# A change to a kernel

A Trainium2 kernel in raw Bass. Each change is traced through the code before it is run; then its result is given, and at the end why.

## The inputs

From the reference program:

~~~python
kernel_name = 'mk_decoder_postln_d1_seqx_r4_22a964'
~~~

The reference program's inputs, by name, type and shape:

~~~text
x: float32 [32, 256, 256]
ctx_1024: float32 [32, 120, 256]
L0_attn_latent_w: float32 [256, 72]
L0_attn_latent_b: float32 [72]
L0_attn_Wd_w: float32 [16, 256, 72]
L0_attn_Wd_b: float32 [16, 72]
L0_attn_out_w: float32 [1152, 256]
L0_attn_out_b: float32 [256]
L0_xattn_Wq: float32 [256, 16, 64]
L0_xattn_Wk: float32 [256, 16, 64]
L0_xattn_Wv: float32 [256, 16, 64]
L0_xattn_Wo: float32 [16, 64, 256]
L0_ffn_gate_w: float32 [16, 256]
L0_ffn_Wg: float32 [16, 512, 256]
L0_ffn_Wu: float32 [16, 512, 256]
L0_ffn_Wd: float32 [16, 256, 512]
L0_ffn_Ws_g: float32 [512, 256]
L0_ffn_Ws_u: float32 [512, 256]
L0_ffn_Ws_d: float32 [256, 512]
~~~

## The kernel

This version passes the check below. Parts that the changes do not touch are left out, as marked.

~~~python
from contextlib import ExitStack
import numpy as np
import concourse.bass as bass
from concourse import mybir
F32 = mybir.dt.float32
F32R = mybir.dt.float32r
U32 = mybir.dt.uint32
ALU = mybir.AluOpType
ACT = mybir.ActivationFunctionType
AXIS = mybir.AxisListType
P = 128
B, T, C = 32, 256, 256
H, L = 16, 72
S, DH = 120, 64
E, F = 16, 512
CAP = int(T * 2.0 / E)
KC = C // P
TT = T // P
NP = H // 2
# ... lines 20 to 22 left out
RING = 4
# ... lines 24 to 28 left out
GATHERS = B * CAP // P
N_W = 2 * KC * F + F // P * C
WD_PARTS = 4
# ... lines 32 to 34 left out
CROSS_SCALE = float(DH) ** -0.5
# ... lines 36 to 42 left out
def upto(J, g, per=1, more=0):
    return J * (BODY * per) + (per * (g + 1) + more)
def upto_seq(J, b, per=1, more=0):
    return J * (SEQS * per) + (per * (b + 1) + more)
def upto_pair(J, pr, per=1, more=0):
    return J * (SEQS // 2 * per) + (per * (pr + 1) + more)
def upto_two(J, b, per=1, more=0):
# ... lines 50 to 54 left out
def seq_exists(J, b):
    return not isinstance(J, int) or 0 <= SEQS * J + b < B
# ... lines 57 to 59 left out
    for J in range(first):
        body(J)
    with eng.bass.Fori(first, end, engines=(eng.engine,), hint_back_edge=True) as J:
        body(J)
    for J in range(end, after):
# ... lines 65 to 73 left out
class Alloc:
    def __init__(self, nc, ctx, tag):
        self.nc, self.ctx, self.tag, self.sems = nc, ctx, tag, []
        ctx.callback(self.clear)
    def sb(self, name, shape, dt=F32):
        return self.ctx.enter_context(self.nc.sbuf_tensor(f"{self.tag}_{name}", shape, dt))
    def split(self, name, shape):
        return self.sb(name + "_hi", shape, F32R), self.sb(name + "_lo", shape, F32R)
    def sem(self, name):
        self.sems.append(self.nc.alloc_semaphore(name=f"{self.tag}_{name}"))
        return self.sems[-1]
# ... lines 85 to 87 left out
def f32(ap):
    return ap.bitcast(F32)
QT = H * L // P
SA_BODY = 32
SA_BODIES = B * NP // SA_BODY
SA_GROUPS = SA_BODY // (2 * NP)
GROUP = 2 * NP
GROUPS = B // 2
def upto_slot(J, g, per=1, more=0):
    return J * (SA_BODY * per) + (per * (g + 1) + more)
def upto_group(J, c, per=1, more=0):
    return J * (SA_GROUPS * per) + (per * (c + 1) + more)
def upto_row(J, c, i, per=1, more=0):
    return J * (2 * SA_GROUPS * per) + (per * (2 * c + i + 1) + more)
def upto_tile(J, t, per=1, more=0):
# ... lines 103 to 107 left out
def pieces(j):
    out, row = [], j * P
    while row < (j + 1) * P:
        h, first = row // L, row % L
        end = min(L, first + (j + 1) * P - row)
        out.append((h, first, end, row - j * P))
        row += end - first
    return out
def moves(piece):
    _, first, end, _ = piece
    return 1 + (end > REST) + (first < REST)
TILE_MOVES = [sum(moves(piece) for piece in pieces(j)) for j in range(QT)]
def moved(J, t):
# ... lines 121 to 143 stand in the diff
        stats, meanvar = al.sb("stats", [P, 2, TT, 6]), al.sb("meanvar", [P, 2, TT, 2])
        var_eps, rstd = al.sb("var_eps", [P, 2, TT]), al.sb("rstd", [P, 2, TT])
        with ExitStack() as first:
            wd_raw = first.enter_context(nc.sbuf_tensor("sa_wd_raw", [P, KC, H * L], F32))
            lw_raw = first.enter_context(nc.sbuf_tensor("sa_lw_raw", [P, KC, P], F32))
            used = KC * (H * L + P)
            first.enter_context(nc.sbuf_tensor("sa_between", [P, (RING + 4) * 2 * 3 * P - used], F32))
# ... lines 151 to 156 left out
        x1 = al.sb("x1", [P, 2, TT, C])
        Q, SC, TR, PV, O = bank[0], bank[1:3], bank[3:5], bank[5], bank[6:8]
        def kv_bank(J, c):
            return PV if isinstance(J, int) and SA_GROUPS * J + c == 0 else Q
        lw_in, w_hi, w_lo, const = al.sem("lw_in"), al.sem("w_hi"), al.sem("w_lo"), al.sem("const")
        wd_in = [al.sem(f"wd_in{n}") for n in range(WD_PARTS)]
        owhi_done, ow_done, obias_in = al.sem("owhi_done"), al.sem("ow_done"), al.sem("obias_in")
# ... lines 164 to 170 stand in the diff
        kv_tr, kvhi_done, kv_done = al.sem("kv_tr"), al.sem("kvhi_done"), al.sem("kv_done")
        ydup_done = al.sem("ydup_done")
        q_mm, qhi_done, qlo_done = al.sem("q_mm"), al.sem("qhi_done"), al.sem("qlo_done")
        s_mm, s_read, exp_done = al.sem("s_mm"), al.sem("s_read"), al.sem("exp_done")
# ... lines 175 to 181 left out
        def wd_part(n):
            return slice(n * H * L // WD_PARTS, (n + 1) * H * L // WD_PARTS)
        KV_MM, KV_TR = 0, 1
        Q_SLOT = (2, 3, 5, 6, 8, 9, 11, 12, 14)
        X_NEXT, X_SPLIT = 3, (8, 11)
        SL, IL, TL, PL, OL = 6, 7, 8, 10, 12
# ... lines 188 to 193 stand in the diff
        def tile_at(m):
            return m // GROUP * QT + Q_SLOT.index(m % GROUP) if m % GROUP in Q_SLOT else None
        def due(J, m, at):
            return [((m - at[i]) // GROUP, i) for i in range(2) if (m - at[i]) % GROUP == 0 and group_exists(J, (m - at[i]) // GROUP)]
        block = ctx.enter_context(nc.Block())
        @block.sync
        def _(sp):
            def load_wd(n):
                sp.dma_start(wd_raw[:, :, wd_part(n)], d["wd"].rearrange("(k p) n -> p k n", p=P)[:, :, wd_part(n)]).then_inc(wd_in[n], 16)
            def load_xT(J, c):
                for i in range(2):
                    sp.dma_start(xT_raw[:, :, i], d["xT"][J * (2 * SA_GROUPS) + (2 * c + i)].rearrange("(k p) t -> p k t", p=P)).then_inc(xT_in, 16)
# ... lines 206 to 208 left out
            load_xT(0, 0)
            for n in range(WD_PARTS):
# ... lines 211 to 218 stand in the diff
                        load_xT(J, c + 1)
                    t = tile_at(m)
                    if t is not None and group_exists(J, c):
                        j = t % QT
                        need_alone(sp, qlo_done, upto_tile(J, t), spare_sp)
                        need(sp, s_mm, upto_slot(J, c * GROUP + 2 * (pieces(j)[-1][0] // 2 - RING) + 1, 2))
                        for h, lo, end, row in pieces(j):
                            n, r, hh = end - lo, h // 2 % RING, h % 2
                            sp.dma_start(f32(q[lo:end, r, hh]), f32(q_tile[row:row + n, t % 2])).then_inc(q_in[t % 2], 16)
                            if end > REST:
                                at = max(lo, REST)
                                sp.dma_start(f32(q[L + at - REST:L + end - REST, r, hh, 0]),
                                             f32(q_tile[row + at - lo:row + n, t % 2, 0])).then_inc(q_in[t % 2], 16)
                            if lo < REST:
                                to = min(end, REST)
                                sp.dma_start(f32(q[AT + lo:AT + to, r, hh, 1]), f32(q_tile[row:row + to - lo, t % 2, 0])).then_inc(q_in[t % 2], 16)
                    if isinstance(J, int) and J == 0 and OW_LOAD <= m < OW_LOAD + OW_PARTS:
                        n = m - OW_LOAD
# ... lines 237 to 243 stand in the diff
                        need(sp, o_read, upto_row(J, c, i - 2))
                        sp.dma_start(x_res[:, i], d["x"][J * (2 * SA_GROUPS) + (2 * c + i)].rearrange("(t p) c -> p t c", p=P)).then_inc(res_in[i], 16)
                    for c, i in due(J, m, X1):
# ... lines 247 to 254 stand in the diff
            pool.memset(half[:], -0.5).then_inc(const, 1)
            pool.memset(minus_low[:], -1.0).then_inc(const, 1)
            pool.memset(f32(kvT_b[:]), 0.0).then_inc(const, 1)
            pool.wait_ge(const, 4)
            pool.memset(f32(q[64:96, :, :, 1]), 0.0).then_inc(const, 1)
            pool.wait_ge(const, 5)
            pool.affine_select(out=minus_low[:], in_=minus_low[:], compare_op=ALU.is_ge, fill=0.0, base=-L,
                               pattern=[[0, 1]], channel_multiplier=1).then_inc(const, 1)
            pool.affine_select(out=mask[:, 0], in_=mask[:, 0], compare_op=ALU.is_ge, fill=MASKED, base=0,
                               pattern=[[-1, P]], channel_multiplier=1).then_inc(const, 1)
            pool.affine_select(out=mask[:, 2], in_=mask[:, 2], compare_op=ALU.is_ge, fill=MASKED, base=0,
                               pattern=[[-1, P]], channel_multiplier=1).then_inc(const, 1)
            pool.wait_ge(const, 8)
            def split_x(J, c, i):
                need(pool, xhi_done, upto_row(J, c, i))
                pool.tensor_tensor(x_lo[:, c % 2, :, i], xT_raw[:, :, i], f32(x_hi[:, c % 2, :, i]), ALU.subtract).then_inc(xlo_done, 1)
            def body(J):
                for m in range(SA_BODY):
# ... lines 273 to 282 left out
                    if slot_exists(J, g):
# ... lines 284 to 286 left out
                        pool.tensor_scalar(y_lo[AT:AT + REST, r], f32(y_hi[0:REST, r]), 1.0, 1.0, ALU.mult, ALU.mult).then_inc(ydup_done, 1)
                        need(pool, ydup_done, upto_slot(J, g))
                    c, u = m // GROUP, m % GROUP
                    if u == KV_MM and group_exists(J, c):
                        need(pool, p_done, upto_slot(J, m - IL, 2))
                        need_alone(pool, kvTa_done, upto_group(J, c), spare_pool)
                        pool.tensor_scalar(kvT_b[0:L, c], f32(kvT_a[0:L, c]), 1.0, 1.0, ALU.mult, ALU.mult).then_inc(kvTb_done, 1)
                        need(pool, kvTb_done, upto_group(J, c, 2, -1))
                        pool.tensor_tensor(kvT_b[AT:AT + REST, c], kvT[0:REST], f32(kvT_b[0:REST, c]), ALU.subtract).then_inc(kvTb_done, 1)
# ... lines 296 to 298 left out
                    for c, i in due(J, m, X1):
                        need(pool, x1_out[i], upto_group(J, c - 1, 16))
                        need_alone(pool, rstd_done, upto_row(J, c, i), spare_pool)
                        for t in range(TT):
                            pool.tensor_scalar(x1[:, i, t], res[:, i, t], meanvar[:, i, t, 0:1], rstd[:, i, t:t + 1],
                                               ALU.subtract, ALU.mult).then_inc(x1_done, 1)
                    for c, i in due(J, m, RES):
                        if isinstance(J, int) and J * SA_GROUPS + c == 0 and i == 0:
                            pool.wait_ge(obias_in, 16)
                        need(pool, res_in[i], upto_group(J, c, 16))
                        for t in range(TT):
                            pool.tensor_tensor(x_res[:, i, t], x_res[:, i, t], obias[:], ALU.add).then_inc(xres_done, 1)
                        need(pool, xres_done, upto_row(J, c, i, TT))
# ... lines 312 to 317 stand in the diff
            first_use = {KV_MM: (w_lo, 1), OL: (ow_done, OW_PARTS)} | {Q_SLOT[2 * n]: (w_lo, n + 2) for n in range(WD_PARTS)}
            def body(J):
                for m in range(SA_BODY):
                    if isinstance(J, int) and J == 0 and m in first_use:
                        pe.wait_ge(*first_use[m])
                    g = m - SL
                    if slot_exists(J, g):
# ... lines 325 to 332 left out
                        for hh in range(2):
# ... lines 334 to 338 left out
                            mm.then_inc(s_mm, 1)
# ... lines 340 to 397 left out
            over_bodies(pe, body, 1, SA_BODIES, SA_BODIES + 1)
        @block.scalar
        def _(act):
            def split_wd(n):
                act.wait_ge(wd_in[n], 16)
                act.activation(wd_hi[:, :, wd_part(n)], wd_raw[:, :, wd_part(n)], ACT.Copy).then_inc(w_hi, 1)
            def split_x(J, c, i):
# ... lines 405 to 410 stand in the diff
                split_x(0, 0, i)
            split_wd(0)
            def body(J):
                for m in range(SA_BODY):
                    c, u = m // GROUP, m % GROUP
                    if u == KV_MM and group_exists(J, c):
# ... lines 417 to 420 left out
                        act.activation(kvT[:].rearrange("p i t -> p (i t)"), kv_bank(J, c)[:], ACT.Identity, bias=lbias[:, 0:1]).then_inc(kvT_done, 1)
                        need(act, s_mm, upto_slot(J, (c - 1) * GROUP - 1, 2))
                        act.activation(kvT_a[:, c].rearrange("p i t -> p (i t)"), kv_bank(J, c)[:], ACT.Identity, bias=lbias[:, 0:1]).then_inc(kvT_done, 1)
# ... lines 424 to 439 left out
                    if slot_exists(J, g):
                        r = g % 2
                        for hh in range(2):
# ... lines 443 to 445 left out
                            act.activation(pT_hi[:, r, hh], TR[hh][:, 0:3 * P], ACT.Copy).then_inc(pThi_done, 1)
                    if u == KV_TR and group_exists(J, c):
                        need(act, kv_tr, upto_group(J, c))
                        need(act, pv_mm, upto_slot(J, (c - 1) * GROUP - 1))
                        act.activation(kv_hi[:, c].rearrange("p i t l -> p (i t l)"), kv_bank(J, c)[:], ACT.Copy).then_inc(kvhi_done, 1)
                    g = m - SL
                    if slot_exists(J, g):
                        r = g % RING
                        for hh in range(2):
                            for t in range(TT):
# ... lines 456 to 458 left out
                                act.activation(prob[:, r, hh, cols], prob[:, r, hh, cols], ACT.Exp, bias=shift[:, r, n:n + 1],
                                               scale=-1.0, accum_out=total[:, r, n:n + 1]).then_inc(exp_done, 1)
# ... lines 461 to 464 left out
                    if isinstance(J, int) and J == 0 and OW_FROM <= m < OW_FROM + OW_PARTS:
# ... lines 466 to 471 stand in the diff
            def split_wd(n):
# ... lines 473 to 478 stand in the diff
            for i in range(2):
                dve.wait_ge(xhi_done, i + 1)
                dve.tensor_tensor(x_lo[:, 0, :, i], xT_raw[:, :, i], f32(x_hi[:, 0, :, i]), ALU.subtract).then_inc(xlo_done, 1)
            split_wd(0)
            def body(J):
                for m in range(SA_BODY):
# ... lines 485 to 521 left out
                    if slot_exists(J, g):
                        r = g % 2
                        for hh in range(2):
                            need(dve, pThi_done, upto_slot(J, g, 2, hh - 1))
                            dve.tensor_tensor(pT_lo[:, r, hh], TR[hh][:, 0:3 * P], f32(pT_hi[:, r, hh]),
                                              ALU.subtract).then_inc(pTlo_done, 1)
                    if u == KV_TR and group_exists(J, c):
                        need(dve, kvhi_done, upto_group(J, c))
                        dve.tensor_tensor(kv_lo[:, c].rearrange("p i t l -> p (i t l)"), kv_bank(J, c)[:],
                                          f32(kv_hi[:, c].rearrange("p i t l -> p (i t l)")), ALU.subtract).then_inc(kv_done, 1)
# ... lines 532 to 547 left out
                    if isinstance(J, int) and J == 0 and OW_FROM <= m < OW_FROM + OW_PARTS:
                        part = slice((m - OW_FROM) * OW_COLS, (m - OW_FROM + 1) * OW_COLS)
# ... lines 550 to 569 stand in the diff
        logits = al.sb("logits", [P, SEQS, TT, E])
        best, rows_total, rows_inverse = al.sb("best", [P, SEQS * TT]), al.sb("rows_total", [P, SEQS * TT]), al.sb("rows_inverse", [P, SEQS * TT])
# ... lines 572 to 582 left out
        pT_hi, pT_lo = al.split("pT", [S, RING, 2, T])
        c_hi, c_lo = al.split("c", [P, RING, T])
        res = al.sb("res", [P, TT, C])
        stats, meanvar = al.sb("stats", [P, TT, 6]), al.sb("meanvar", [P, TT, 2])
# ... lines 587 to 606 stand in the diff
        v_mm, vhi_done, vlo_done = al.sem("v_mm"), al.sem("vhi_done"), al.sem("vlo_done")
        k_mm, khi_done, klo_done = al.sem("k_mm"), al.sem("khi_done"), al.sem("klo_done")
        q_mm, qhi_done, qlo_done = al.sem("q_mm"), al.sem("qhi_done"), al.sem("qlo_done")
        s_mm, max_done, exp_done = al.sem("s_mm"), al.sem("max_done"), al.sem("exp_done")
# ... lines 611 to 623 left out
            al.sem("spare_dve"), al.sem("spare_pool"), al.sem("spare_act"), al.sem("spare_pe"), al.sem("spare_sp"))
        QL, SL, IL, TL, CL, OL = 2, 4, 5, 6, 8, 10
# ... lines 626 to 632 stand in the diff
            u = (m - at) // BODY
            return u if (m - at) % BODY == 0 and (not isinstance(J, int) or 0 <= J + u < BODIES) else None
        def bc(ap):
            return ap.rearrange("p (n o) -> p n o", o=1).broadcast_to([P, ap.shape[1], E])
        block = ctx.enter_context(nc.Block())
        @block.sync
        def _(sp):
            def body(J):
                if isinstance(J, int) and J == BODIES:
                    sp.wait_ge(v_mm, 2 * B)
                    sp.wait_ge(k_mm, B // 2 * NP)
# ... lines 644 to 662 stand in the diff
                    if seq_exists(J, i - 3):
                        k = (i - 3) % 2
# ... lines 665 to 670 left out
            for i in range(2):
                sp.wait_ge(x2_out[i], 32 * (B // 2))
            sp.wait_ge(x2T_out, 16 * B)
        @block.gpsimd
        def _(pool):
# ... lines 676 to 683 stand in the diff
            for q in range(SEQS):
                pool.iota(first_token[:, q], pattern=[[T * SEQS, BODIES]], base=T * q, channel_multiplier=0,
                          allow_small_or_imprecise_dtypes=True).then_inc(first_done, 1)
            def body(J):
                for m in range(BODY):
# ... lines 689 to 701 left out
                    if isinstance(J, int) and J == BODIES and m == X0_IN:
                        pool.wait_ge(v_mm, 2 * B)
                        pool.wait_ge(k_mm, B // 2 * NP)
# ... lines 705 to 707 left out
                        for t in range(TILES):
                            pool.indirect_dma_start(first.x_raw[:, 0, t], None, d["x2"][0:SEQS * TILES].rearrange("b t c -> (b t) c"),
                                                    bass.IndirectOffsetOnAxis(ap=token_of[:, 0, t:t + 1], axis=0)).then_inc(first.x_in, 16)
                    if isinstance(J, int) and J == BODIES and m == W0_LO:
                        pool.wait_ge(first.hi_done, 1)
                        for part in range(N_W // 512):
                            at = slice(part * 512, part * 512 + 512)
                            pool.tensor_tensor(first.lo[:, at], first.raw[:, at], f32(first.hi[:, at]),
                                               ALU.subtract).then_inc(first.lo_done, 1)
# ... lines 717 to 723 stand in the diff
                        pe.wait_ge(*first_use[m])
                    u = group_at(J, m, SCORES)
                    if u is not None:
                        need(pe, x2Tlo_done, at_most(upto_seq(J, (m - X2T) // NP), B))
                        need_alone(pe, score_done, J + (u + 1), spare_pe)
                        for t in range(TT):
                            mm = pe.transpose(SCORES_T[:, t * P:t * P + P], score[:, t], ident[:])
                        mm.then_inc(s_tr, 1)
                    u = group_at(J, m, COLS)
                    if u is not None:
# ... lines 734 to 737 left out
                        pe.transpose(INDEX_T, index_f[:], ident[0:SEQS * E, 0:SEQS * E]).then_inc(iv_tr, 1)
# ... lines 739 to 839 left out
                    if step_exists(J, g):
# ... lines 841 to 844 left out
                        for t in range(TT):
                            tk = slice(t * P, t * P + P)
                            mm = three(pe, O[:, t * C:t * C + C], c_hi[:, r, tk], c_lo[:, r, tk], w["wo"][0][:, p], w["wo"][1][:, p],
                                       p == 0 and t == 0, p == NP - 1)
                        mm.then_inc(o_mm, 1)
# ... lines 850 to 860 stand in the diff
                        pr = m // (2 * NP)
                        need(act, c_in, upto_pair(J, pr, 32))
                        need(act, v_mm, upto_pair(J, pr - 1, 4))
                        need(act, k_mm, upto_pair(J, pr - 1, NP))
                        act.activation(cT_hi[:], cT_raw[:], ACT.Copy).then_inc(chi_done, 1)
                    if m % NP == 0 and seq_exists(J, m // NP):
                        b = m // NP
# ... lines 868 to 883 stand in the diff
                        for hh in range(2):
                            ins = act.activation(v_hi[:, b % 2, n * NP // 2:(n + 1) * NP // 2, hh * 2 * DH:hh * 2 * DH + DH],
                                                 M[0:S, :].rearrange("s (p h k) -> s p h k", h=2, k=DH)[:, :, hh], ACT.Copy)
                        ins.then_inc(vhi_done, 1)
                    g = m - QL
                    if step_exists(J, g):
# ... lines 890 to 892 left out
                        act.activation(q_hi[:, r], Q, ACT.Copy).then_inc(qhi_done, 1)
# ... lines 894 to 902 left out
                    if step_exists(J, g):
# ... lines 904 to 906 left out
                        act.activation(c_hi[:, r], CX[:, 0:T], ACT.Copy).then_inc(cxhi_done, 1)
# ... lines 908 to 913 left out
                    if m % NP == X2T % NP and seq_exists(J, (m - X2T) // NP):
# ... lines 915 to 918 left out
                        act.activation(x2T[:, 0].rearrange("p k t -> p (k t)"), XT[:], ACT.Copy).then_inc(x2Thi_done, 1)
                    if m % NP == GATE % NP and seq_exists(J, (m - GATE) // NP):
# ... lines 921 to 923 left out
                        act.activation(logits_T[:], GATE_T, ACT.Copy).then_inc(gT_done, 1)
# ... lines 925 to 938 left out
                    if isinstance(J, int) and J == BODIES and m == W0_HI:
                        act.wait_ge(first.loaded, 48)
                        act.activation(first.hi[:], first.raw[:], ACT.Copy).then_inc(first.hi_done, 1)
# ... lines 942 to 953 stand in the diff
                        need(dve, chi_done, upto_pair(J, m // (2 * NP)))
                        dve.tensor_tensor(cT_lo[:], cT_raw[:], f32(cT_hi[:]), ALU.subtract).then_inc(clo_done, 1)
                    if m % NP == 0 and seq_exists(J, m // NP):
                        b = m // NP
# ... lines 958 to 971 stand in the diff
                        for hh in range(2):
                            at = (slice(None), b % 2, slice(n * NP // 2, (n + 1) * NP // 2), slice(hh * 2 * DH, hh * 2 * DH + DH))
                            ins = dve.tensor_tensor(v_lo[at], M[0:S, :].rearrange("s (p h k) -> s p h k", h=2, k=DH)[:, :, hh],
                                                    f32(v_hi[at]), ALU.subtract)
                        ins.then_inc(vlo_done, 1)
                    if m % NP == NORM % NP and seq_exists(J, (m - NORM) // NP):
# ... lines 978 to 1099 left out
CHUNK = 512
CHUNKS = B * CAP // CHUNK
XBODY = 2 * CHUNKS
XBODIES = E // 2
TILES = CHUNK // P
WG, WU, WD = slice(0, KC * F), slice(KC * F, 2 * KC * F), slice(2 * KC * F, 2 * KC * F + FT * C)
class FirstExpert:
    def __init__(self, al):
        with ExitStack() as lent:
            self.raw = lent.enter_context(al.nc.sbuf_tensor("first_w_raw", [P, N_W], F32))
            self.hi, self.lo = (lent.enter_context(al.nc.sbuf_tensor(f"first_w_{n}", [P, N_W], F32R)) for n in ("hi", "lo"))
            self.x_raw = lent.enter_context(al.nc.sbuf_tensor("first_x_raw", [P, 2, TILES, C], F32))
        self.x_in = al.sem("first_x_in")
        self.loaded, self.hi_done, self.lo_done = al.sem("first_w_in"), al.sem("first_w_hi_done"), al.sem("first_w_lo_done")
class ExpertWeights:
    def __init__(self, al, first):
        al.sb("first", [P, 3 * N_W + 2 * TILES * C])
        self.w_raw = [first.raw, al.sb("w_raw", [P, N_W])]
        self.w_hi, self.w_lo = ([own, next_] for own, next_ in zip((first.hi, first.lo), al.split("w", [P, N_W])))
        self.w_in = [first.loaded, al.sem("w_in")]
        self.whi_done, self.wlo_done = al.sem("whi_done"), al.sem("wlo_done")
        self.shared = [(al.sb(n + "_raw", [P, k, KC * F // k]), *al.split(n, [P, k, KC * F // k]))
                       for n, k in (("sg", KC), ("su", KC), ("sd", FT))]
        self.shared_in, self.shared_hi = al.sem("shared_in"), al.sem("shared_hi")
def load_expert(sp, raw, loaded, d, e):
    for part, name, inner in ((WG, "eg", F), (WU, "eu", F), (WD, "ed", C)):
        sp.dma_start(raw[:, part].rearrange("p (k n) -> p k n", n=inner),
                     d[name][e].rearrange("(k p) n -> p k n", p=P)).then_inc(loaded, 16)
def experts(nc, bank, ident, weight_of, token_of, ahead, first, d):
    with ExitStack() as ctx:
        al = Alloc(nc, ctx, "ex")
        w_raw, w_hi, w_lo, w_in, whi_done, wlo_done = (
            ahead.w_raw, ahead.w_hi, ahead.w_lo, ahead.w_in, ahead.whi_done, ahead.wlo_done)
        tokens, to_tokens = al.sb("tokens", [P, 2, GATHERS], U32), al.sb("to_tokens", [P, 2, GATHERS], U32)
        x_raw = first.x_raw
        x_hi, x_lo = al.split("x", [P, 2, KC, CHUNK])
# ... lines 1136 to 1139 left out
        x_in = [first.x_in, al.sem("x_in1")]
# ... lines 1141 to 1156 left out
        const, shared_lo = al.sem("const"), al.sem("shared_lo")
        sx_in = [al.sem(f"sx_in{i}") for i in range(2)]
        y_out = [al.sem(f"y_out{i}") for i in range(2)]
        res_in = al.sem("res_in")
# ... lines 1161 to 1167 left out
        def starts(J, b, n=0):
            return isinstance(J, int) and 2 * J + b == n
        def n_of(J, n, per=1, more=0):
# ... lines 1171 to 1180 left out
        def _(sp):
# ... lines 1182 to 1210 left out
        def _(pool):
# ... lines 1212 to 1250 left out
        def _(pe):
# ... lines 1252 to 1334 left out
        def _(act):
            def body(J):
                for m in range(XBODY):
# ... lines 1338 to 1369 left out
                    if exists(J, n):
# ... lines 1371 to 1373 left out
                        for t in range(2):
                            j = (n % CHUNKS) * TILES + t
                            ins = act.activation(out[:, i, t], DB[0][:, t * C:t * C + C], ACT.Copy,
                                                 scale=weight_of[:, J * 2 + n // CHUNKS, j:j + 1])
# ... lines 1378 to 1401 left out
        def _(dve):
# ... lines 1403 to 1446 left out
            def shared_body(J):
                for m in range(2):
# ... lines 1449 to 1464 left out
                    if two_exists(J, b):
# ... lines 1466 to 1476 left out
                        for fp in range(FP):
                            need(dve, shhi_done, upto_two(J, b, FP, fp - FP + 1))
                            dve.tensor_tensor(h_lo[:, i, 2 * fp:2 * fp + 2, 0:T], hid[:, fp].rearrange("p (f t) -> p f t", t=T),
                                              f32(h_hi[:, i, 2 * fp:2 * fp + 2, 0:T]), ALU.subtract).then_inc(shlo_done, 1)
# ... lines 1481 to 1489 left out
def program(nc, d):
    with ExitStack() as ctx:
        al = Alloc(nc, ctx, "all")
        bank = [ctx.enter_context(nc.psum_tensor(f"bank{i}", [P, 512], F32)) for i in range(8)]
        ident = al.sb("ident", [P, P])
        token_of = al.sb("token_of", [P, E, GATHERS], U32)
        weight_of = al.sb("weight_of", [P, E, GATHERS])
        made = al.sem("made")
        with nc.Block() as block:
            @block.gpsimd
            def _(pool):
                pool.memset(ident[:], 0.0).then_inc(made, 1)
                pool.wait_ge(made, 1)
                pool.affine_select(out=ident[:], in_=ident[:], compare_op=ALU.not_equal, fill=1.0, base=0,
                                   pattern=[[-1, P]], channel_multiplier=1).then_inc(made, 1)
                pool.wait_ge(made, 2)
# ... lines 1506 to 1514 stand in the diff
def kernel(**inputs):
# ... lines 1516 to 1550 left out
~~~

## The check

Each version is built for the chip and then run in the instruction-level simulator with its race detector on. The run must end, and the outputs must be finite and agree with the reference within bounds. A version can fail by a data race, a semaphore race, a deadlock, NaN or inf, wrong values, a read of memory that it has not written, or a refusal by the build. The simulator fills memory that was never written with NaN and refuses most reads of bytes that still belong to an earlier tile.

## Change 1, to the kernel above

~~~diff
--- before.py
+++ after.py
@@ -121,23 +121,41 @@
     later, t = divmod(t, SA_GROUPS * QT)
     own = [n for k, n in enumerate(TILE_MOVES * SA_GROUPS) if k % 2 == t % 2]
     return J * (16 * sum(own)) + 16 * (later * sum(own) + sum(own[:t // 2 + 1]))
-def self_attention(nc, bank, ident, wv_raw, wv_in, d):
+CROSS = ("wv", "wk", "wq", "wo")
+class CrossAhead:
+    def __init__(self, al):
+        self.shapes = {n: [P, NP, C] if n == "wo" else [P, KC, H * DH] for n in CROSS}
+        wv_raw = al.sb("wv_raw", [P, KC * H * DH])
+        self.x_raw = al.sb("x_raw", [P, 2, TT, C])
+        self.cT_raw = al.sb("cT_raw", [P, KC, 2, S])
+        with ExitStack() as lent:
+            self.w = {n: tuple(lent.enter_context(al.nc.sbuf_tensor(f"cross_{n}_{part}", self.shapes[n], F32R)) for part in ("hi", "lo"))
+                      for n in CROSS}
+            lent.enter_context(al.nc.sbuf_tensor("cross_between", [P, 2 * T], F32))
+            self.raw = [wv_raw[:]] + [lent.enter_context(al.nc.sbuf_tensor(f"cross_{n}_raw", [P, KC * H * DH], F32))[:] for n in CROSS[1:]]
+        self.w_in = [al.sem(f"{n}_in") for n in CROSS]
+        self.w_hi, self.w_lo = al.sem("w_hi"), al.sem("w_lo")
+        self.x_in, self.c_in = [al.sem(f"x_in{i}") for i in range(2)], al.sem("c_in")
+        self.x1_out = [al.sem(f"x1_out{i}") for i in range(2)]
+    def flat(self, n):
+        return [part[:].rearrange("p k n -> p (k n)") for part in self.w[CROSS[n]]]
+def self_attention(nc, bank, ident, cross, d):
     with ExitStack() as ctx:
         al = Alloc(nc, ctx, "sa")
+        x_hi, x_lo = al.split("xT", [P, 2, KC, 2, T])
+        q_tile = al.sb("q_tile", [P, 2, 2, 2, T], F32R)
+        q = al.sb("q", [P, RING, 2, 2, 2, T], F32R)
+        kvT = al.sb("kvT", [P, 2, T])
+        kvT_a, kvT_b = al.sb("kvT_a", [P, 2, 2, T], F32R), al.sb("kvT_b", [P, 2, 2, T], F32R)
         wd_hi, wd_lo = al.split("wd", [P, KC, H * L])
         lw_hi, lw_lo = al.split("lw", [P, KC, P])
+        xT_raw = al.sb("xT_raw", [P, KC, 2, T])
         ow = al.sb("ow", [P, 2, H * C], F32R)
         qbias, lbias, obias = al.sb("qbias", [P, QT]), al.sb("lbias", [P, 1]), al.sb("obias", [P, C])
         minus_low = al.sb("minus_low", [P, 1])
         mask = al.sb("mask", [P, 3, P])
         half = al.sb("half", [P, TT])
-        xT_raw = al.sb("xT_raw", [P, KC, 2, T])
-        x_hi, x_lo = al.split("xT", [P, 2, KC, 2, T])
-        kvT = al.sb("kvT", [P, 2, T])
-        kvT_a, kvT_b = al.sb("kvT_a", [P, 2, 2, T], F32R), al.sb("kvT_b", [P, 2, 2, T], F32R)
         kv_hi, kv_lo = al.split("kv", [P, 2, 2, TT, P])
-        q_tile = al.sb("q_tile", [P, 2, 2, 2, T], F32R)
-        q = al.sb("q", [P, RING, 2, 2, 2, T], F32R)
         shift = al.sb("shift", [P, RING, 4])
         total = al.sb("total", [P, RING, 4])
         inverse = al.sb("inverse", [P, RING, 4])
@@ -164,7 +182,7 @@
         ow_in = [al.sem(f"ow_in{n}") for n in range(4)]
         xT_in = al.sem("xT_in")
         res_in = [al.sem(f"res_in{i}") for i in range(2)]
-        x1_out = [al.sem(f"x1_out{i}") for i in range(2)]
+        x1_out = cross.x1_out
         q_in = [al.sem(f"q_in{i}") for i in range(2)]
         xhi_done, xlo_done, xres_done = al.sem("xhi_done"), al.sem("xlo_done"), al.sem("xres_done")
         kvT_mm, kvT_done, kvTa_done, kvTb_done = al.sem("kvT_mm"), al.sem("kvT_done"), al.sem("kvTa_done"), al.sem("kvTb_done")
@@ -188,6 +206,7 @@
         LAST = GROUP - 2
         RES_IN, RES = (13, 14), (GROUP + 6, GROUP + 9)
         READ, STATS, RSTD, X1 = (LAST + OL + 1, LAST + OL + 2), (GROUP + 14, 2 * GROUP + 2), (GROUP + 15, 2 * GROUP + 3), (2 * GROUP + 2, 2 * GROUP + 5)
+        CROSS_SPLIT = 7
         OW_LOAD, OW_FROM, OW_PARTS = 3, 5, 4
         OW_COLS = 2 * H * C // OW_PARTS
         ow_flat, ow_raw_flat = ow[:].rearrange("p a n -> p (a n)"), ow_raw[:].rearrange("p a n -> p (a n)")
@@ -211,8 +230,19 @@
                 load_wd(n)
             sp.dma_start(obias[:], d["obias"]).then_inc(obias_in, 16)
             sp.wait_ge(const, 8)
+            def load_cross():
+                for i in range(2):
+                    sp.wait_ge(x1_out[i], 16)
+                    sp.dma_start(cross.x_raw[:, i], d["x1"][i].rearrange("(t p) c -> p t c", p=P)).then_inc(cross.x_in[i], 16)
+                    sp.dma_start(cross.cT_raw[:, :, i], d["ctxT"][i].rearrange("(k p) s -> p k s", p=P)).then_inc(cross.c_in, 16)
+                sp.wait_ge(q_mm, QT * GROUPS)
+                for n in range(1, len(CROSS)):
+                    src = d["wo"].rearrange("p (k n) -> p k n", k=NP) if CROSS[n] == "wo" else d[CROSS[n]].rearrange("(k p) n -> p k n", p=P)
+                    sp.dma_start(cross.raw[n].rearrange("p (k n) -> p k n", k=cross.shapes[CROSS[n]][1]), src).then_inc(cross.w_in[n], 16)
             def body(J):
                 for m in range(SA_BODY):
+                    if isinstance(J, int) and J == SA_BODIES and m == 0:
+                        load_cross()
                     c, u = m // GROUP, m % GROUP
                     if u == X_NEXT and group_exists(J, c + 1):
                         need(sp, xlo_done, upto_row(J, c, 1))
@@ -237,7 +267,7 @@
                         part = slice(n % 2 * (H * C // 2), (n % 2 + 1) * (H * C // 2))
                         sp.dma_start(ow_raw[:, n // 2, part], d["ow_a" if n < 2 else "ow_b"][:, part]).then_inc(ow_in[n], 16)
                     if isinstance(J, int) and J == 0 and m == OW_LOAD + OW_PARTS:
-                        sp.dma_start(wv_raw[:], d["wv"].rearrange("(k p) n -> p k n", p=P)).then_inc(wv_in, 16)
+                        sp.dma_start(cross.raw[0].rearrange("p (k n) -> p k n", k=KC), d["wv"].rearrange("(k p) n -> p k n", p=P)).then_inc(cross.w_in[0], 16)
                     for c, i in due(J, m, RES_IN):
                         if isinstance(J, int) and J == 0 and c == 0 and i == 0:
                             sp.wait_ge(ow_done, OW_PARTS)
@@ -247,8 +277,6 @@
                         need(sp, x1_done, upto_row(J, c, i, TT))
                         sp.dma_start(d["x1"][J * (2 * SA_GROUPS) + (2 * c + i)].rearrange("(t p) c -> p t c", p=P), x1[:, i]).then_inc(x1_out[i], 16)
             over_bodies(sp, body, 2, SA_BODIES - 1, SA_BODIES + 1)
-            for i in range(2):
-                sp.wait_ge(x1_out[i], 16 * GROUPS)
         @block.gpsimd
         def _(pool):
             pool.memset(mask[:], 0.0).then_inc(const, 1)
@@ -312,6 +340,10 @@
                     for c, i in due(J, m, RSTD):
                         need(pool, ve_done, upto_row(J, c, i))
                         pool.tensor_tensor(rstd[:, i], var_eps[:, i], half[:], ALU.pow).then_inc(rstd_done, 1)
+                    if isinstance(J, int) and J == SA_BODIES and m == CROSS_SPLIT + len(CROSS) - 1:
+                        hi, lo = cross.flat(len(CROSS) - 1)
+                        pool.wait_ge(cross.w_hi, len(CROSS))
+                        pool.tensor_tensor(lo, cross.raw[-1], f32(hi), ALU.subtract).then_inc(cross.w_lo, 1)
             over_bodies(pool, body, 2, SA_BODIES - 1, SA_BODIES + 1)
         @block.tensor
         def _(pe):
@@ -405,6 +437,14 @@
                 need(act, xT_in, upto_group(J, c, 32))
                 need(act, q_mm, upto_tile(J, (c - 1) * QT - 1))
                 act.activation(x_hi[:, c % 2, :, i], xT_raw[:, :, i], ACT.Copy).then_inc(xhi_done, 1)
+            def split_cross(n):
+                act.wait_ge(cross.w_in[n], 16)
+                act.wait_ge(q_mm, QT * GROUPS)
+                act.wait_ge(q_in[0], moved(0, GROUPS * QT - 2))
+                act.wait_ge(q_in[1], moved(0, GROUPS * QT - 1))
+                act.wait_ge(s_mm, 2 * B * NP)
+                act.activation(cross.flat(n)[0], cross.raw[n], ACT.Copy,
+                               scale=CROSS_SCALE if CROSS[n] == "wq" else 1.0).then_inc(cross.w_hi, 1)
             act.wait_ge(lw_in, 48)
             act.activation(lw_hi[:], lw_raw[:], ACT.Copy).then_inc(w_hi, 1)
             for i in range(2):
@@ -466,6 +506,8 @@
                         act.wait_ge(ow_in[m - OW_FROM], 16)
                         part = slice((m - OW_FROM) * OW_COLS, (m - OW_FROM + 1) * OW_COLS)
                         act.activation(ow_flat[:, part], ow_raw_flat[:, part], ACT.Copy).then_inc(owhi_done, 1)
+                    if isinstance(J, int) and J == SA_BODIES and CROSS_SPLIT <= m < CROSS_SPLIT + len(CROSS):
+                        split_cross(m - CROSS_SPLIT)
             over_bodies(act, body, 2, SA_BODIES - 1, SA_BODIES + 1)
         @block.vector
         def _(dve):
@@ -473,6 +515,11 @@
                 at = (slice(None), slice(None), wd_part(n))
                 dve.wait_ge(w_hi, n + 2)
                 dve.tensor_tensor(wd_lo[at], wd_raw[at], f32(wd_hi[at]), ALU.subtract).then_inc(w_lo, 1)
+            def split_cross(n):
+                hi, lo = cross.flat(n)
+                dve.wait_ge(cross.w_hi, n + 1)
+                dve.scalar_tensor_tensor(out=lo, in0=cross.raw[n], scalar=CROSS_SCALE if CROSS[n] == "wq" else 1.0, in1=f32(hi),
+                                         op0=ALU.mult, op1=ALU.subtract).then_inc(cross.w_lo, 1)
             dve.wait_ge(w_hi, 1)
             dve.tensor_tensor(lw_lo[:], lw_raw[:], f32(lw_hi[:]), ALU.subtract).then_inc(w_lo, 1)
             dve.wait_ge(const, 8)
@@ -550,20 +597,18 @@
                         dve.wait_ge(owhi_done, m - OW_FROM + 1)
                         dve.scalar_tensor_tensor(out=ow_flat[:, part], in0=f32(ow_flat[:, part]), scalar=minus_low[:, 0:1],
                                                  in1=ow_raw_flat[:, part], op0=ALU.mult, op1=ALU.add).then_inc(ow_done, 1)
+                    if isinstance(J, int) and J == SA_BODIES and CROSS_SPLIT <= m < CROSS_SPLIT + len(CROSS) - 1:
+                        split_cross(m - CROSS_SPLIT)
             over_bodies(dve, body, 2, SA_BODIES - 1, SA_BODIES + 1)
-def cross_attention(nc, bank, ident, weight_of, token_of, first, wv_raw, wv_in, d):
+def cross_attention(nc, bank, ident, weight_of, token_of, first, cross, d):
     with ExitStack() as ctx:
         al = Alloc(nc, ctx, "ca")
-        names = ("wv", "wq", "wk", "wo")
-        shapes = {"wq": [P, KC, H * DH], "wk": [P, KC, H * DH], "wv": [P, KC, H * DH], "wo": [P, NP, C]}
-        w = {n: al.split(n, shapes[n]) for n in ("wv", "wk")}
-        cT_raw = al.sb("cT_raw", [P, KC, 2, S])
+        al.sb("cross", [P, len(CROSS) * 2 * KC * H * DH])
+        w, x_raw, cT_raw = cross.w, cross.x_raw, cross.cT_raw
         cT_hi, cT_lo = al.split("cT", [P, KC, 2, S])
-        w |= {n: al.split(n, shapes[n]) for n in ("wq", "wo")}
         gate = al.sb("gate", [P, KC, 2, E], F32R)
         gate_raw = al.sb("gate_raw", [P, KC, E])
         half = al.sb("half", [P, TT])
-        x_raw = al.sb("x_raw", [P, 2, TT, C])
         x_res = al.sb("x_res", [P, TT, C])
         xT_hi, xT_lo = al.split("xT", [P, 2, KC, T])
         logits_T = al.sb("logits_T", [2 * E, T])
@@ -587,20 +632,14 @@
         var_eps, rstd = al.sb("var_eps", [P, TT]), al.sb("rstd", [P, TT])
         x2 = al.sb("x2", [P, 2, TT, C])
         x2T = al.sb("x2T", [P, 2, KC, T], F32R)
-        with ExitStack() as before:
-            raw = [wv_raw[:].rearrange("p k n -> p (k n)")] + [
-                before.enter_context(nc.sbuf_tensor(f"ca_{n}_raw", [P, KC * H * DH], F32))[:] for n in names[1:]]
         k_hi, k_lo = al.split("k", [P, 2, NP, 2 * S])
         v_hi, v_lo = al.split("v", [S, 2, NP, 3 * DH])
         SC, QK, TR, CX, O, XT, M = bank[0:2], *bank[2:8]
         Q, K = QK[:, 0:T], QK[:, T:T + 2 * S]
         SCORES_T, VALUE_T, INDEX_T = XT[0:SEQS * E, 0:T], XT[0:CAP, SEQS * E:2 * SEQS * E], XT[0:CAP, 0:SEQS * E]
         GATE_T, LOGITS = M[0:2 * E, 0:T], M[:, T:T + TT * 2 * E]
-        w_in = [wv_in] + [al.sem(f"{n}_in") for n in names[1:]]
-        w_hi, w_lo, const = al.sem("w_hi"), al.sem("w_lo"), al.sem("const")
-        gate_in = al.sem("gate_in")
-        x_in = [al.sem(f"x_in{i}") for i in range(2)]
-        c_in, res_in = al.sem("c_in"), al.sem("res_in")
+        const, gate_in, gatehi_done, gate_done = al.sem("const"), al.sem("gate_in"), al.sem("gatehi_done"), al.sem("gate_done")
+        x_in, c_in, res_in = cross.x_in, cross.c_in, al.sem("res_in")
         x2_out = [al.sem(f"x2_out{i}") for i in range(2)]
         chi_done, clo_done = al.sem("chi_done"), al.sem("clo_done")
         x_tr, xThi_done, xTlo_done = al.sem("x_tr"), al.sem("xThi_done"), al.sem("xTlo_done")
@@ -626,7 +665,7 @@
         NORM, X2T, GATE = 18, 20, 21
         SOFT = (SEQS - 1) * NP + GATE + 1
         SCORES, ROUNDS = SOFT + NP, CAP // 8
-        COLS = SCORES + NP + 4
+        COLS = SCORES + 2 * NP + 4
         ROUND_AT = (SCORES + 1, SCORES + NP - 1, SCORES + NP, SCORES + NP + 1)
         W0_HI, W0_LO, X0_IN = 4, 5, 8
         def group_at(J, m, at):
@@ -644,19 +683,18 @@
                     load_expert(sp, first.raw[:], first.loaded, d, 0)
                 for i in range(SEQS):
                     pr = i // 2
-                    if i % 2 == 0 and seq_exists(J, i):
+                    if isinstance(J, int) and J == 0 and i == 0:
+                        sp.dma_start(gate_raw[:], d["gate"].rearrange("(k p) e -> p k e", p=P)).then_inc(gate_in, 16)
+                    if isinstance(J, int) and J == 0 and i == 2:
+                        for k in range(2):
+                            sp.wait_ge(cross.x1_out[k], 16 * GROUPS)
+                    if i % 2 == 0 and seq_exists(J, i) and not (isinstance(J, int) and J == 0 and i == 0):
                         need(sp, clo_done, upto_pair(J, pr - 1))
                         for k in range(2):
                             sp.dma_start(cT_raw[:, :, k], d["ctxT"][J * SEQS + (i + k)].rearrange("(k p) s -> p k s", p=P)).then_inc(c_in, 16)
-                    if seq_exists(J, i):
+                    if seq_exists(J, i) and not (isinstance(J, int) and J == 0 and i < 2):
                         need(sp, x_tr, upto_seq(J, i - 2))
                         sp.dma_start(x_raw[:, i % 2], d["x1"][J * SEQS + i].rearrange("(t p) c -> p t c", p=P)).then_inc(x_in[i % 2], 16)
-                    if isinstance(J, int) and J == 0 and i < 2:
-                        for n in (1, 2) if i == 0 else (3,):
-                            src = d[names[n]].rearrange("(k p) n -> p k n", p=P) if n < 3 else d[names[n]].rearrange("p (k n) -> p k n", k=NP)
-                            sp.dma_start(raw[n].rearrange("p (k n) -> p k n", k=shapes[names[n]][1]), src).then_inc(w_in[n], 16)
-                        if i == 1:
-                            sp.dma_start(gate_raw[:], d["gate"].rearrange("(k p) e -> p k e", p=P)).then_inc(gate_in, 16)
                     if seq_exists(J, i - 2):
                         need(sp, o_read, upto_seq(J, i - 3))
                         sp.dma_start(x_res[:], d["x1"][J * SEQS + (i - 2)].rearrange("(t p) c -> p t c", p=P)).then_inc(res_in, 16)
@@ -676,8 +714,10 @@
             pool.memset(half[:], -0.5).then_inc(const, 1)
             zeros = [k_hi[0:DH, :, :, S:2 * S], k_lo[0:DH, :, :, S:2 * S], k_hi[DH:P, :, :, 0:S], k_lo[DH:P, :, :, 0:S],
                      v_hi[:, :, :, DH:2 * DH], v_lo[:, :, :, DH:2 * DH]]
-            pool.wait_ge(w_lo, len(names))
             for n, t in enumerate(zeros):
+                if n == 4:
+                    for i in range(2):
+                        pool.wait_ge(cross.x1_out[i], 16 * GROUPS)
                 pool.wait_ge(const, n + 1)
                 pool.memset(f32(t), 0.0).then_inc(const, 1)
             pool.wait_ge(const, 7)
@@ -717,7 +757,7 @@
             over_bodies(pool, body, 1, BODIES, BODIES + 1)
         @block.tensor
         def _(pe):
-            first_use = {1: (w_lo, 1), QL: (w_lo, 3), SL: (const, 7), OL: (w_lo, 5)}
+            first_use = {SL: (const, 7), GATE: (gate_done, 1)}
             def body(J):
                 for m in range(BODY):
                     if isinstance(J, int) and J == 0 and m in first_use:
@@ -850,11 +890,6 @@
             over_bodies(pe, body, 2, BODIES, BODIES + 2)
         @block.scalar
         def _(act):
-            def split(n):
-                act.wait_ge(w_in[n], 16)
-                act.activation(w[names[n]][0][:].rearrange("p k n -> p (k n)"), raw[n], ACT.Copy,
-                               scale=CROSS_SCALE if names[n] == "wq" else 1.0).then_inc(w_hi, 1)
-            split(0)
             def body(J):
                 for m in range(BODY):
                     if m % (2 * NP) == 0 and seq_exists(J, m // NP):
@@ -868,16 +903,14 @@
                         need(act, x_tr, upto_seq(J, b))
                         need(act, q_mm, upto(J, (b - 1) * NP - 1))
                         act.activation(xT_hi[:, b % 2].rearrange("p k t -> p (k t)"), XT[:], ACT.Copy).then_inc(xThi_done, 1)
-                    if isinstance(J, int) and J == 0 and m == 0:
-                        split(1)
-                        split(2)
-                    if isinstance(J, int) and J == 0 and m == 2:
-                        split(3)
+                    if isinstance(J, int) and J == 0 and m == OL:
                         act.wait_ge(gate_in, 16)
-                        act.activation(gate[:, :, 0], gate_raw[:], ACT.Copy).then_inc(w_hi, 1)
-                        act.wait_ge(w_lo, 4)
+                        act.activation(gate[:, :, 0], gate_raw[:], ACT.Copy).then_inc(gatehi_done, 1)
                     if m % NP in (1, 2) and seq_exists(J, m // NP):
                         b, n = m // NP, m % NP - 1
+                        if isinstance(J, int) and J == 0 and m == 1:
+                            for i in range(2):
+                                act.wait_ge(cross.x1_out[i], 16 * GROUPS)
                         need(act, v_mm, upto_seq(J, b, 2, n - 1))
                         if n == 0:
                             need(act, cx_mm, upto(J, (b - 1) * NP - 1))
@@ -942,12 +975,6 @@
             over_bodies(act, body, 2, BODIES, BODIES + 2)
         @block.vector
         def _(dve):
-            def split(n):
-                dve.wait_ge(w_hi, n + 1)
-                hi, lo = (t[:].rearrange("p k n -> p (k n)") for t in w[names[n]])
-                dve.scalar_tensor_tensor(out=lo, in0=raw[n], scalar=CROSS_SCALE if names[n] == "wq" else 1.0, in1=f32(hi),
-                                         op0=ALU.mult, op1=ALU.subtract).then_inc(w_lo, 1)
-            split(0)
             def body(J):
                 for m in range(BODY):
                     if m % (2 * NP) == 0 and seq_exists(J, m // NP):
@@ -958,14 +985,9 @@
                         need(dve, xThi_done, upto_seq(J, b))
                         dve.tensor_tensor(xT_lo[:, b % 2].rearrange("p k t -> p (k t)"), XT[:],
                                           f32(xT_hi[:, b % 2].rearrange("p k t -> p (k t)")), ALU.subtract).then_inc(xTlo_done, 1)
-                    if isinstance(J, int) and J == 0 and m == 0:
-                        split(1)
-                        split(2)
-                    if isinstance(J, int) and J == 0 and m == 2:
-                        split(3)
-                        dve.wait_ge(w_hi, 5)
-                        dve.tensor_tensor(gate[:, :, 1], gate_raw[:], f32(gate[:, :, 0]), ALU.subtract).then_inc(w_lo, 1)
-                        dve.wait_ge(w_lo, 4)
+                    if isinstance(J, int) and J == 0 and m == OL:
+                        dve.wait_ge(gatehi_done, 1)
+                        dve.tensor_tensor(gate[:, :, 1], gate_raw[:], f32(gate[:, :, 0]), ALU.subtract).then_inc(gate_done, 1)
                     if m % NP in (1, 2) and seq_exists(J, m // NP):
                         b, n = m // NP, m % NP - 1
                         need(dve, vhi_done, upto_seq(J, b, 2, n - 1))
@@ -1506,9 +1528,9 @@
         first = FirstExpert(al)
         with ExitStack() as attention:
             early = Alloc(nc, attention, "early")
-            wv_raw, wv_in = early.sb("wv_raw", [P, KC, H * DH]), early.sem("wv_in")
-            self_attention(nc, bank, ident, wv_raw, wv_in, d)
-            cross_attention(nc, bank, ident, weight_of, token_of, first, wv_raw, wv_in, d)
+            cross = CrossAhead(early)
+            self_attention(nc, bank, ident, cross, d)
+            cross_attention(nc, bank, ident, weight_of, token_of, first, cross, d)
         with ExitStack() as moe:
             ahead = ExpertWeights(Alloc(nc, moe, "ahead"), first)
             experts(nc, bank, ident, weight_of, token_of, ahead, first, d)
~~~

### Trace

1. The diff in order.
- `CrossAhead`: `wv_raw`, `x_raw`, `cT_raw` owned; eight `cross_*_hi/lo`, `cross_between` and three raws lent; semaphores `w_in`, `w_hi`, `w_lo`, `x_in`, `c_in`, `x1_out` in "early".
- `self_attention`: `x_hi/x_lo`, `q_tile`, `q`, `kvT`, `kvT_a/b` first, then `wd`, `lw`, `xT_raw`; `x1_out` from `cross`.
- SP: `load_cross` at J = 8, m = 0; final `x1_out` waits removed.
- ACT, DVE, Pool: `split_cross` at J = 8, m = 7 to 10.
- `cross_attention`: `w`, `x_raw`, `cT_raw` from `cross`; filler `al.sb("cross")`; raws and splits removed; new `gatehi_done`, `gate_done`; `COLS` 8 later; first loads skipped; new `x1_out` waits on SP, Pool, ACT; PE `first_use` changed.
- `program`: builds `CrossAhead(early)`.

2. Which bytes do the lent tensors share? Each weight is 2048 floats, 8 KiB. From the base after `cT_raw`, in KiB: wv_hi 0-8, wv_lo 8-16, wk_hi 16-24, wk_lo 24-32, wq_hi 32-40, wq_lo 40-48, wo_hi 48-56, wo_lo 56-64, between 64-66, wk_raw 66-74, wq_raw 74-82, wo_raw 82-90. Self attention from the same base: x_hi 0-8, x_lo 8-16, q_tile 16-24, q 24-56, kvT 56-58, kvT_a 58-62, kvT_b 62-66, wd_hi 66-75, wd_lo 75-84, lw 84-86, xT_raw 86-90. The weights lie on x, q and kvT buffers, the raws on wd, lw and xT_raw, and `ow` starts at 90, clear of both.

3. Are wd, lw and xT_raw dead when the raws land? `sp.wait_ge(q_mm, QT * GROUPS)` asks for 144 = 9 × 16. The last tile has Q_SLOT 14 of group 15. Those matmuls read wd and x_lo, so every x split from xT_raw precedes them, and the kvT matmuls reading lw precede them on PE; the Trainium skill (TensorE) says matmuls complete in program order. Closed by the q_mm wait.

4. Can this SP wait deadlock? It stands at J = 8, m = 0. The last q moves were issued at J = 7, m = 30, each after `need_alone(sp, qlo_done, ...)`. PE needs from SP only moves already issued. The last x1 stores follow `load_cross` but do not gate q_mm. No cycle.

5. Does `sp.wait_ge(x1_out[i], 16)` really mean the first store? The DMA page warns that stores in flight sharing a semaphore can fill each other's count. Pool's X1 does `need(pool, x1_out[i], upto_group(J, c - 1, 16))` before rewriting x1, and SP stores only after x1_done. So store c is issued only after store c-1 landed on that semaphore. At 16 row i of group 0 is in DRAM, which is `d["x1"][i]`. Closed.

6. Are the bytes under the weights free at m = 7? ACT waits for w_in[n], q_mm 144, both q_in totals and s_mm 2·32·8 = 512. For q_in: `moved(0, 142)` gives divmod(142, 18) = (7, 16), own[:9], all nine even entries, eight times; `moved(0, 143)` gives (7, 17), all odd entries. These are final totals, so q_tile has been read and q written by DMA. Scores run at lag 6, the last at J = 8, m = 5; s_mm 512 covers q and both kvT_a/b. The kvT transposes and the kvT_b copy feed work earlier on PE. x_hi/x_lo are covered by q_mm.

7. DVE and Pool carry no such waits of their own. DVE has `dve.wait_ge(cross.w_hi, n + 1)`; Pool has `pool.wait_ge(cross.w_hi, len(CROSS))`. ACT raises w_hi after its waits and is the only incrementer, so the order carries over. wo_lo at 56-64 is written by Pool after w_hi 4, hence after s_mm 512. Each low write also lies apart from the raws: 66-90 is read, 0-64 is written. wq gets `CROSS_SCALE` in both parts; Pool's wo needs no scale. The operands are all SBUF, legal for Pool.

8. Who fills the weights before PE uses them, now that `first_use` lost w_lo? ACT, DVE and Pool write them in the first block, and PE reads them in the second. This rests on the block's end ordering all engines; self attention's semaphores are also cleared there and its SBUF reused. The builder's exit is unseen, but the existing overlays between the phases need the same order. `al.sb("cross", [P, 4*2*2*1024])` is 64 KiB, the first ca allocation, so it covers exactly 0-64.

9. With the final SP waits gone, the last x1 stores may run into the second block. Their semaphore is now in "early", so `clear` of "sa" does not hit it. Its source, the sa x1 buffer, must survive. Pool waits for 16·16 before zeroing v_hi, ACT before v_hi at m = 1, and DVE's v_lo follows vhi_done. SP waits at i = 2 before d["x1"][2] and later are read. d["x1"][0] into x_res comes at i = 2, after it. Whether x1 lies only under v depends on left-out allocations and cannot be placed exactly.

10. Counts of the skipped loads: c_in gets 16 twice = 32 = `upto_pair(0, 0, 32)`; x_in[i] 16 each. `x_raw` and `cT_raw` are owned, never under sa buffers. Sequence 2 waits for x_tr and pair 1 for clo_done as before.

11. Gate: DMA at i = 0, ACT at m = 10, DVE after `gatehi_done`, PE waits gate_done at m = 21. The first gate step has (m - 21)//8 = 0, so m = 21; m = 13 gives -1. The wait stands at the top of that step. const reaches 1 + 6 = 7 and Pool's loop waits on nothing PE must do. Closed.

12. `FirstExpert` spans 3·12 + 8 = 44 KiB from the common base. Beneath it now: wv_raw 0-8, x_raw 8-12, cT_raw 12-13.9, wv pair to 29.9, wk pair to 45.9. wq starts beyond 44. The prefetch waits for v_mm 2B and k_mm all; V of the last sequence comes after its x transposes in program order on PE, so x_raw is dead too. This explains the order wv, wk, wq, wo.

13. `COLS`: CAP 32 and 128-row gathers point to SEQS 4, BODY 32, SCORES 54; COLS goes 66 to 74, m = 2 to m = 10, u = -2 in both. The last group lands at J = 9, inside PE's end of BODIES + 2. The next rounds start at 87, so index data survives; m % 8 stays 2, the same phase for bank XT.

14. Space: self attention grows by x_raw 4096 + cT_raw 1920 = 6016 bytes. Its total includes lines left out (prob, ow_raw, y), so it cannot be formed. Cross attention holds the same items as before.

15. No fault follows from the printed lines. The riskiest access is the write of wk, wq, wo and their lows over live q and kvT buffers, closed by `act.wait_ge(s_mm, 2 * B * NP)` with the q_in totals. Residual doubts are the sa space, the x1 placement, and the block exit. The forecast is a pass.

Verdict before the run: it passes the check (chance of passing: 75 in 100).

### Result

The version passed the check.

## Why change 1 passed

A near version failed with a data race:

~~~text
RaceCondition: Single-core race (core 0)
WRITE(ca_v_lo) without proper synchronization with prior op READ(sa_x1) that updates early_x1_out0 to 256, but this WRITE only waited on early_x1_out0 >= 240. The prior op is SDMA packets on HWDGE queue of SP (qSPDynamicHW) engines 0,1,2,3,4,5,6,7,8,9,10,11,12,13,14,15 (#1122 on engine 0).
Prior Instruction I-1042 :  SP DMACopy wait:S[sa_x1_done]>=62 out=[dt.float32@mid_x1_set+1966080:[[256, 128], [32768, 2], [1, 256]]] in=[dt.float32@sa_x1_set:[[1024, 128], [256, 2], [1, 256]]] queue=qSPDynamicHW mode=Copy oob_is_err=True cce_op=AluOpType.bypass single_packet=False ant_dge_precooked=True  update:S[early_x1_out0]+=16
[cut]
~~~

From that version to this one:

~~~diff
--- before.py
+++ after.py
@@ -716,4 +716,7 @@
                      v_hi[:, :, :, DH:2 * DH], v_lo[:, :, :, DH:2 * DH]]
             for n, t in enumerate(zeros):
+                if n == 4:
+                    for i in range(2):
+                        pool.wait_ge(cross.x1_out[i], 16 * GROUPS)
                 pool.wait_ge(const, n + 1)
                 pool.memset(f32(t), 0.0).then_inc(const, 1)
@@ -906,4 +909,7 @@
                     if m % NP in (1, 2) and seq_exists(J, m // NP):
                         b, n = m // NP, m % NP - 1
+                        if isinstance(J, int) and J == 0 and m == 1:
+                            for i in range(2):
+                                act.wait_ge(cross.x1_out[i], 16 * GROUPS)
                         need(act, v_mm, upto_seq(J, b, 2, n - 1))
                         if n == 0:
~~~

The change removes SP's closing waits `sp.wait_ge(x1_out[i], 16 * GROUPS)`. The last stores of `sa_x1` may therefore still be reading SBUF when cross attention starts writing its own buffers there.

The near version shows where this breaks. A `WRITE(ca_v_lo)` conflicts with a `READ(sa_x1)` whose store brings `early_x1_out0` to 256, while the write had waited only for 240. 240 is 15 × 16, the value Pool's `need(pool, x1_out[i], upto_group(J, c - 1, 16))` asks for in group 15. `sa_x1_done>=62` and offset 1966080 = 30 × 65536 mark row 30, which is i = 0 of that group. The part shown names no writing engine. It is likely Pool's zeroing memset of `v_lo`.

This version adds `pool.wait_ge(cross.x1_out[i], 16 * GROUPS)` at n == 4, ahead of both the `v_hi` and `v_lo` memsets. It adds the same wait on ACT before the first `v_hi` copy, and DVE's `v_lo` write follows through `vhi_done`. 16 × 16 = 256 is the final total.

The rule comes from the message and from the DMA page: only the full completion count shows that a transfer is finished, so here the engines that write over the stores' source wait for it, directly or through another semaphore.

On a chip. No chip run of this version is shown, and a pass in the simulator leaves that open.

The trace in hindsight. The forecast was right. Step 9 decided it: it named the removed waits, the store source `x1`, and the Pool and ACT waits for 256 with `vhi_done` behind them. 

Step 9 left the placement of `x1` open. The message confirms that `ca_v_lo` overlaps it, and the pass shows that no other unprotected overlap was flagged. Step 14's sum could not be formed, and the accepted build settles that the space suffices. Step 8 rested on the unseen block exit, where the pass reported no race. Step 13 inferred SEQS 4 and BODY 32 because their lines are left out.

To carry over. When a kernel drops the wait for its last stores at the end of a phase, find each next-phase buffer that reuses the stores' source bytes and check that every engine writing it first waits, directly or through another semaphore, for the final completion count, not the count one store short.
